# A change to a kernel

A Trainium2 kernel in raw Bass. Each change is traced through the code before it is run; then its result is given, and at the end why.

## The inputs

From the reference program:

~~~python
kernel_name = 'mk_gnn_resnorm_d1_gnn_r32_4e9b6c'
_drawn_inputs = setup_inputs
def setup_inputs(seed: int=0):
    np.random.seed(seed)
    _w = jnp.asarray
    def _rec_inputs():
        import jax
        import jax.numpy as jnp
        _gk = jax.random.key(seed)
        x = -0.000202 + 1 * jax.random.normal(jax.random.fold_in(_gk, 1), (3125, 128), jnp.float32)
        _s = jax.random.randint(jax.random.fold_in(_gk, 2), (25000,), 0, 3125, jnp.int32)
        _d = jax.random.randint(jax.random.fold_in(_gk, 3), (25000,), 0, 3125, jnp.int32)
        _loop = jnp.arange(3125, dtype=jnp.int32)
        src = jnp.concatenate([_s, _d, _loop])
        dst = jnp.concatenate([_d, _s, _loop])
        _o = jnp.argsort(dst, stable=True)
        src = src[_o]
        dst = dst[_o]
        edge_attr_128 = -8.513e-05 + 0.999844 * jax.random.normal(jax.random.fold_in(_gk, 12), (53125, 128), jnp.float32)
        return (x, src, dst, edge_attr_128)
    x, src, dst, edge_attr_128 = _rec_inputs()
    def _L0_gnn_setup():
        import jax, jax.numpy as jnp
        import numpy as np
        N_NODES = 50000
        N_EDGES = 20000
        EMB = 128
        BN_EPS = 1e-05
        key = jax.random.key(seed)
        ks = jax.random.split(key, 8)
        node_feat = jax.random.normal(ks[0], (N_NODES, EMB), dtype=jnp.float32)
        edge_feat = jax.random.normal(ks[1], (N_EDGES, EMB), dtype=jnp.float32)
        src = jax.random.randint(ks[2], (N_EDGES,), 0, N_NODES, dtype=jnp.int64)
        dst = jax.random.randint(ks[3], (N_EDGES,), 0, N_NODES, dtype=jnp.int64)
        eps = jnp.zeros((1,), dtype=jnp.float32)
        W1 = jax.random.normal(ks[4], (EMB, 2 * EMB), dtype=jnp.float32) * (1.0 / np.sqrt(EMB))
        b1 = jnp.zeros((2 * EMB,), dtype=jnp.float32)
        gamma = jnp.ones((2 * EMB,), dtype=jnp.float32)
        beta = jnp.zeros((2 * EMB,), dtype=jnp.float32)
        W2 = jax.random.normal(ks[5], (2 * EMB, EMB), dtype=jnp.float32) * (1.0 / np.sqrt(2 * EMB))
        b2 = jnp.zeros((EMB,), dtype=jnp.float32)
        return {'node_feat': node_feat, 'edge_feat': edge_feat, 'src': src, 'dst': dst, 'eps': eps, 'W1': W1, 'b1': b1, 'gamma': gamma, 'beta': beta, 'W2': W2, 'b2': b2}
    _L0_gnn_all = _L0_gnn_setup()
    _L0_gnn_in = {k: v for k, v in _L0_gnn_all.items() if k in ('eps', 'W1', 'b1', 'gamma', 'beta', 'W2', 'b2')}
    del _L0_gnn_all
    return {'x': x, 'src': src, 'dst': dst, 'edge_attr_128': edge_attr_128, 'L0_gnn_eps': _L0_gnn_in['eps'], 'L0_gnn_W1': _L0_gnn_in['W1'], 'L0_gnn_b1': _L0_gnn_in['b1'], 'L0_gnn_gamma': _L0_gnn_in['gamma'], 'L0_gnn_beta': _L0_gnn_in['beta'], 'L0_gnn_W2': _L0_gnn_in['W2'], 'L0_gnn_b2': _L0_gnn_in['b2']}
def setup_inputs(seed=0):
    import zlib
    import numpy as np
    out = dict(_drawn_inputs(seed))
    spreads = {'L0_gnn_b1': (0.0, 0.1),
     'L0_gnn_gamma': (1.0, 0.2),
     'L0_gnn_beta': (0.0, 0.1),
     'L0_gnn_b2': (0.0, 0.1)}
    factors = {}
    for name, (base, spread) in spreads.items():
        noise = np.random.default_rng([zlib.crc32(name.encode()), seed]).standard_normal(out[name].shape)
        drawn = base * np.exp(spread * noise) if base else spread * noise
        out[name] = jnp.asarray(drawn.astype(out[name].dtype))
    for name, factor in factors.items():
        out[name] = (out[name] * factor).astype(out[name].dtype)
    return out
~~~

## The kernel

This version passes the check below. Parts that the changes do not touch are left out, as marked.

~~~python
from contextlib import ExitStack
import concourse.bass as bass
from concourse import mybir
ALU = mybir.AluOpType
ACT = mybir.ActivationFunctionType
AX_X = mybir.AxisListType.X
F32 = mybir.dt.float32
F16 = mybir.dt.float16
BF16 = mybir.dt.bfloat16
I32 = mybir.dt.int32
P = 128
BANK = 512
LN_EPS = 1e-5
BN_EPS = 1e-5
ROWS = 2
GROUP = P * ROWS
WIN = 20
CHUNK = 3
STEPS_A = 12
ORDER = "CCGCGCCGCGCCGCGG"
LAG = 2
A_C = ORDER.count("C")
A_G = ORDER.count("G")
FILLS = ((3, 5), (5, 8), (8, 10), (10, 12))
B_C = 4
HALF = 4
RING = 4
RING_C = 3
SPARE = 72
PAD = 8192
PARTS = 3
def gnn_layer(nc, x, src, dst, edge, eps, w1, b1, gamma, beta, w2, b2, out):
    N, D = x.shape
    E = src.shape[0]
    H = w1.shape[1]
    HH = H // P
    NT = -(-N // P)
    NL = N - (NT - 1) * P
    NB = -(-N // BANK)
    Q = -(-E // (2 * GROUP))
    QW = 2 * GROUP
    QL = E - (Q - 1) * QW
    G = 2 * Q
    GL = E - (G - 1) * GROUP
    T = G * ROWS
    GC = STEPS_A * A_C
    GF = A_G
    CHUNKS = A_C // CHUNK
    STEP_W = A_C + A_G
    WA = GF
    WB = WA + STEPS_A * STEP_W
    GB = GC + GF + STEPS_A * A_G
    TILES = [-(-NT // (hi - lo)) for lo, hi in FILLS]
    NT_C = max(n * (hi - lo) for n, (lo, hi) in zip(TILES, FILLS))
    STARTS = [0] + [2 * ((lo * A_C * GROUP * N // E - SPARE // 2) // 2) for lo, hi in FILLS]
    CNT = 2 * -(-(-(-(GC - 1) * GROUP * N // E) + SPARE // 2 + WIN) // 2)
    SIZES = [hi - lo for lo, hi in zip(STARTS, STARTS[1:] + [CNT])]
    EARLY = list(range(STARTS[-1] // BANK))
    PLAIN = list(range(-(-CNT // BANK), NB - 1))
    BLOCKS = EARLY + PLAIN + list(range(len(EARLY), PLAIN[0])) + [NB - 1]
    LAST = 3
    KEYS = NT * WIN
    HJ = 2 * ROWS
    assert D == P and H == HH * P and GL > 0 and Q <= P and 4 * Q <= BANK and QW - QL <= GL
    assert A_G < G - GB < 2 * HALF + 2 and KEYS <= BANK and max(SIZES) <= BANK and NT == 4 * (NB - 1) + 1
    assert A_C == CHUNKS * CHUNK and A_C % RING_C == 0 and STEP_W % RING == 0 and HALF < A_G and RING_C < RING
    assert STEPS_A % 2 == 0 and ORDER[0] == "C" and CHUNKS > 1
    assert max(TILES) <= STEP_W and FILLS[-1][1] == STEPS_A and NT <= B_C * (G - GB - 1)
    place_c = [p for p in range(STEP_W) if ORDER[p] == "C"]
    place_g = [p for p in range(STEP_W) if ORDER[p] == "G"]
    def halves(n):
        return (0, HALF), (HALF, n)
    def width(b):
        return min(BANK, N - b * BANK)
    def rows_of(t):
        return NL if t == NT - 1 else P
    x_main = x[0:(NT - 1) * P, :].rearrange("(t p) d -> p t d", p=P)
    out_v = out[0:(NT - 1) * P, :].rearrange("(t p) d -> p t d", p=P)
    with ExitStack() as ctx:
        def sb(name, shape, dt=F32):
            return ctx.enter_context(nc.sbuf_tensor(name, shape, dt))
        def sem(name):
            return ctx.enter_context(nc.semaphore(name))
        big = sb("big", [P, NT_C * CNT // 2])
        at = [0]
        def part(n):
            v = big[:, at[0]:at[0] + n]
            at[0] += n
            assert at[0] <= NT_C * CNT // 2
            return v
        cnt = big[:, :].bitcast(F16).rearrange("p (t n) -> p t n", t=NT_C)
        cnt32 = big[:, :].rearrange("p (t n) -> p t n", t=NT_C)
        hT = part(HH * N).rearrange("p (h n) -> p h n", h=HH)
        oN = part(NT * D).rearrange("p (t d) -> p t d", d=D)
        hit_all = part(NB * BANK).rearrange("p (b n) -> p b n", b=NB)
        msg = part(ROWS * D).rearrange("p (j d) -> p j d", d=D)
        at[0] = 0
        srcf, dstf, dstm, keyf, lof = (part(QW)[0:Q, :] for _ in range(5))
        hiq, loq = (part(QW)[0:Q, :].bitcast(I32) for _ in range(2))
        xr = part(NT * D).rearrange("p (t d) -> p t d", d=D)
        T_SET = -(-at[0] // (CNT // 2))
        at[0] = 0
        xN = sb("xN", [P, NT, D])
        xp = sb("xp", [P, NT_C, PARTS, D], BF16)
        aggT = sb("aggT", [P, N + WIN])
        w1_sb = sb("w1_sb", [P, H])
        w2_sb = sb("w2_sb", [P, HH, D])
        col = sb("col", [P, 3, HH])
        row = sb("row", [1, D + 1])
        ones = sb("ones", [P, P])
        zeros = sb("zeros", [P, P])
        diff = sb("diff", [P, P])
        ident = sb("ident", [P, P])
        iota_w = sb("iota_w", [P, HALF * ROWS, WIN])
        iota_k = sb("iota_k", [P, KEYS], F16)
        iota_b = sb("iota_b", [P, BANK])
        b2e = sb("b2e", [P, D + 1])
        srcq = sb("srcq", [Q, QW], I32)
        dstq = sb("dstq", [Q, QW], I32)
        ends = sb("ends", [Q, 4])
        endd = sb("endd", [Q, 4, Q])
        low = sb("low", [P, G])
        high = sb("high", [P, G])
        lowi = sb("lowi", [P, G], I32)
        firsts_a = sb("firsts_a", [1, (STEPS_A + 1) * STEP_W], I32)
        gaps = sb("gaps", [P, 3, G])
        most = sb("most", [P, 4])
        TESTS = 8 + len(FILLS)
        bad = sb("bad", [P, TESTS + 1])
        tick = sb("tick", [P, 4])
        wide = sb("wide", [P, 1], I32)
        dcol = sb("dcol", [P, Q, HJ])
        rel = sb("rel", [P, T + 2 * HALF])
        key = sb("key", [P, T])
        nlo = sb("nlo", [P, Q, HJ])
        srci = sb("srci", [P, Q, HJ], I32)
        idx = sb("idx", [P, 2, A_G * ROWS], I32)
        ebuf = sb("ebuf", [P, CHUNKS, CHUNK, ROWS * D])
        erest = sb("erest", [P, CHUNKS, CHUNK, ROWS * D])
        elast = sb("elast", [P, CHUNKS, CHUNK, ROWS * D], BF16)
        egat = sb("egat", [P, A_G, ROWS * D])
        grow = sb("grow", [P, ROWS, D])
        hit = sb("hit", [P, CHUNKS, CHUNK * ROWS, WIN], BF16)
        hit_f = sb("hit_f", [P, A_G, ROWS, WIN])
        hit_k = sb("hit_k", [P, RING_C, ROWS, KEYS], F16)
        far = sb("far", [P, ROWS, P], F16)
        hit_l = sb("hit_l", [P, RING_C, ROWS, P], F16)
        bst = sb("bst", [P, HH, NB, 6])
        bag = sb("bag", [P, HH, 2])
        sd = sb("sd", [P, HH])
        rsd = sb("rsd", [P, HH])
        scl = sb("scl", [P, HH])
        ms = sb("ms", [P, HH])
        sft = sb("sft", [P, HH])
        epsc = sb("epsc", [P, 2])
        rl = sb("rl", [P, 2, BANK])
        lst = sb("lst", [P, NT, 6])
        lag = sb("lag", [P, NT, 2])
        lsd = sb("lsd", [P, NT])
        lrs = sb("lrs", [P, NT])
        lnb = sb("lnb", [P, NT])
        warm = sb("warm", [1, 1])
        ps = ctx.enter_context(nc.psum_tensor("ps", [P, 8, BANK], F32))
        SUMS = RING
        dst_loaded = sem("dst_loaded")
        src_loaded = sem("src_loaded")
        x_loaded = sem("x_loaded")
        x_padded = sem("x_padded")
        weights_loaded = sem("weights_loaded")
        tail_loaded = sem("tail_loaded")
        constants_made = sem("constants_made")
        ident_made = sem("ident_made")
        src_padded = sem("src_padded")
        dst_rows_made = sem("dst_rows_made")
        src_rows_made = sem("src_rows_made")
        src_clipped = sem("src_clipped")
        ends_found = sem("ends_found")
        ends_spread = sem("ends_spread")
        ends_shared = sem("ends_shared")
        rows_turned = sem("rows_turned")
        b2_shared = sem("b2_shared")
        b2_ready = sem("b2_ready")
        low_steps = sem("low_steps")
        lowi_made = sem("lowi_made")
        firsts_ordered = sem("firsts_ordered")
        tests_made = sem("tests_made")
        turned_copied = sem("turned_copied")
        slots_made = sem("slots_made")
        path_known = sem("path_known")
        x_turned = sem("x_turned")
        x_scaled = sem("x_scaled")
        x_parts_made = sem("x_parts_made")
        pads_zeroed = sem("pads_zeroed")
        x_rest_made = sem("x_rest_made")
        x_b2_added = sem("x_b2_added")
        indices_staged = sem("indices_staged")
        chunk_hits_made = sem("chunk_hits_made")
        half_hits_made = sem("half_hits_made")
        key_hits_made = sem("key_hits_made")
        window_summed = sem("window_summed")
        window_added = sem("window_added")
        counts_made = sem("counts_made")
        counts_stored = sem("counts_stored")
        first_counts_added = sem("first_counts_added")
        sums_complete = sem("sums_complete")
        block_multiplied = sem("block_multiplied")
        block_added = sem("block_added")
        gen_edges_loaded = sem("gen_edges_loaded")
        gather_released = sem("gather_released")
        gen_rows_gathered = sem("gen_rows_gathered")
        gen_indices_staged = sem("gen_indices_staged")
        gen_messages_made = sem("gen_messages_made")
        gen_hits_made = sem("gen_hits_made")
        gen_products_made = sem("gen_products_made")
        zeros_made = sem("zeros_made")
        hidden_made = sem("hidden_made")
        hidden_stored = sem("hidden_stored")
        hidden_stats_made = sem("hidden_stats_made")
        hidden_moments_made = sem("hidden_moments_made")
        deviation_made = sem("deviation_made")
        scale_steps = sem("scale_steps")
        table_warmed = sem("table_warmed")
        relu_half0_made = sem("relu_half0_made")
        half1_scaled = sem("half1_scaled")
        relu_half1_made = sem("relu_half1_made")
        rows_made = sem("rows_made")
        row_stats_made = sem("row_stats_made")
        row_moments_made = sem("row_moments_made")
        row_deviations_made = sem("row_deviations_made")
        row_inverses_made = sem("row_inverses_made")
        row_shifts_made = sem("row_shifts_made")
        rows_normalised = sem("rows_normalised")
        rows_written = sem("rows_written")
        slot_gathered = [sem(f"slot_gathered{k}") for k in range(A_G)]
        distances_made = sem("distances_made")
        place_hits_made = sem("place_hits_made")
        edge_rest_made = sem("edge_rest_made")
        edge_parts_made = sem("edge_parts_made")
        chunk_loaded = [sem(f"chunk_loaded{a}") for a in range(CHUNKS)]
        slot_loaded = [sem(f"slot_loaded{k}") for k in range(A_G)]
        def load_firsts(eng, name, i):
            regs = [eng.alloc_register(f"{name}{n}") for n in range(STEP_W)]
            eng.load(regs, firsts_a[0:1, bass.ds(i * STEP_W, STEP_W)])
            return [nc.snap(r, donate=True, min_val=0, max_val=CNT - WIN if ORDER[(n - LAG) % STEP_W] == "C" else N - 1)
                    for n, r in enumerate(regs)]
        def upper(v):
            return v.bitcast(BF16).rearrange("p (c two) -> p c two", two=2)[:, :, 1]
# ... lines 248 to 255 left out
        def _(sp):
# ... lines 257 to 262 left out
            def chunk(c, a):
                sp.dma_start(ebuf[:, a, :, :], edge_g[:, bass.ds(c * CHUNK, CHUNK), :]).then_inc(chunk_loaded[a], 16)
            def slot(g, k):
                sp.dma_start(egat[:, k, :], edge_g[:, bass.ds(g, 1), :].rearrange("p a c -> p (a c)")
                             ).then_inc(slot_loaded[k], 16)
# ... lines 268 to 274 left out
                def group(g):
                    sp.dma_start(ebuf[:, 0, 0, :], edge_g[:, g, :]).then_inc(gen_edges_loaded, 16)
# ... lines 277 to 288 left out
            with sp.Else():
# ... lines 290 to 305 left out
                for n in range(G - 1 - GB):
                    k = n % A_G
                    sp.wait_ge(window_summed, WB - STEP_W + place_g[k] + 1 if n == k else WB + k + 1)
                    slot(GB + n, k)
                k = (G - 1 - GB) % A_G
# ... lines 311 to 315 left out
            for b in range(NB):
                t0, t1 = 4 * b, min(4 * b + 4, NT)
                sp.wait_ge(rows_normalised, t1)
                if t1 < NT:
                    sp.dma_start(out_v[:, t0:t1, :], oN[:, t0:t1, :]).then_inc(rows_written, 16)
                else:
                    sp.dma_start(out[(NT - 1) * P:N, :], oN[0:NL, NT - 1, :]).then_inc(rows_written, 16)
            sp.wait_ge(rows_written, 16 * NB)
        @block.gpsimd
        def _(pool):
            nc.gpsimd.memset(xN[:, NT - 1, :], 0.0).then_inc(x_padded, 1)
            nc.gpsimd.iota(diff[:, :], [[1, P]], base=0, channel_multiplier=-1,
                           allow_small_or_imprecise_dtypes=True).then_inc(constants_made, 1)
            nc.gpsimd.memset(ones[:, :], 1.0).then_inc(constants_made, 1)
            nc.gpsimd.iota(iota_w[:, :, :], [[0, HALF * ROWS], [1, WIN]], base=0, channel_multiplier=0,
                           allow_small_or_imprecise_dtypes=True).then_inc(constants_made, 1)
            nc.gpsimd.iota(iota_k[:, :], [[1, KEYS]], base=0, channel_multiplier=0,
                           allow_small_or_imprecise_dtypes=True).then_inc(constants_made, 1)
            nc.gpsimd.iota(iota_b[:, :], [[1, BANK]], base=0, channel_multiplier=0,
                           allow_small_or_imprecise_dtypes=True).then_inc(constants_made, 1)
            pool.wait_ge(path_known, 1)
            flag = pool.value_load(wide[0:1, 0:1], min_val=0, max_val=1)
            src_c = srci[:, :, :].rearrange("p q k -> p (q k)")
            def gather(to, ix, op=ALU.bypass):
                pool.sem_inc(gather_released, 1)
                return nc.gpsimd.indirect_dma_start(to, None, x[:, :], bass.IndirectOffsetOnAxis(ap=ix, axis=0),
                                                    compute_op=op)
            with pool.If(flag != 0):
                with pool.Fori(0, G) as g:
                    pool.wait_ge(gen_messages_made, g * 2)
                    nc.gpsimd.tensor_copy(idx[:, 0, 0:ROWS], src_c[:, bass.ds(g * ROWS, ROWS)]).then_inc(gen_indices_staged, 1)
                    pool.wait_ge(gen_indices_staged, g + 1)
                    for j in range(ROWS):
                        gather(grow[:, j, :], idx[:, 0, j:j + 1]).then_inc(gen_rows_gathered, 16)
                    pool.wait_ge(gen_rows_gathered, g * 32 + 32)
            with pool.Else():
                def fetch(s, a, n):
                    nc.gpsimd.tensor_copy(idx[:, a, 0:n * ROWS],
                                          src_c[:, bass.ds(s * (A_G * ROWS) + GC * ROWS, n * ROWS)]
                                          ).then_inc(indices_staged, 1)
                    pool.wait_ge(indices_staged, s + 1)
                    for k in range(n):
                        pool.wait_ge(slot_loaded[k], s * 16 + 16)
                        for j in range(ROWS):
                            m = k * ROWS + j
                            gather(egat[:, k, j * D:(j + 1) * D], idx[:, a, m:m + 1],
                                   ALU.add).then_inc(slot_gathered[k], 16)
                def fetched(s):
                    for k in range(A_G):
                        pool.wait_ge(slot_gathered[k], s * (16 * ROWS) + 16 * ROWS)
                for a in range(2):
                    fetch(a, a, A_G)
                with pool.Fori(1, (STEPS_A + 2) // 2) as i:
                    for a in range(2):
                        fetched(i * 2 + (a - 2))
                        fetch(i * 2 + a, a, A_G)
                fetched(STEPS_A)
                fetch(STEPS_A + 2, 0, G - GB - A_G)
            pool.wait_ge(x_turned, NB)
            pool.wait_ge(x_parts_made, 1)
            pool.wait_ge(x_rest_made, 1)
            pool.wait_ge(b2_ready, 2)
            nc.gpsimd.tensor_tensor(xN[:, :, :], xN[:, :, :], b2e[:, 0:D].unsqueeze(1).to_broadcast([P, NT, D]),
                                    ALU.add).then_inc(x_b2_added, 1)
        @block.scalar
        def _(act):
            act.dma_start(xN[:, 0:NT - 1, :], x_main).then_inc(x_loaded, 16)
            act.wait_ge(x_padded, 1)
            act.dma_start(xN[0:NL, NT - 1, :], x[(NT - 1) * P:N, :]).then_inc(x_loaded, 16)
            act.dma_start(row[0:1, 0:D], b2.unsqueeze(0)).then_inc(weights_loaded, 16)
            act.dma_start(row[0:1, D:D + 1], eps.unsqueeze(0)).then_inc(weights_loaded, 16)
            act.dma_start(w1_sb[:, :], w1).then_inc(weights_loaded, 16)
            act.dma_start(w2_sb[:, :, :], w2.rearrange("(h p) d -> p h d", p=P)).then_inc(weights_loaded, 16)
            for k, v in enumerate((b1, gamma, beta)):
                act.dma_start(col[:, k, :], v.rearrange("(h p) -> p h", p=P),
                              allow_slow_non_contiguous=True).then_inc(weights_loaded, 16)
            act.wait_ge(constants_made, 2)
            nc.scalar.activation(warm[0:1, 0:1], ones[0:1, 0:1], ACT.Sqrt).then_inc(table_warmed, 1)
            act.wait_ge(src_loaded, 32)
            act.wait_ge(src_padded, 1)
            nc.scalar.activation(srcf, srcq[:, :], ACT.Relu).then_inc(src_clipped, 1)
            nc.scalar.activation(dstm, srcq[:, :], ACT.Relu, scale=-1.0).then_inc(src_clipped, 1)
            act.wait_ge(x_loaded, 32)
            nc.scalar.activation(xp[:, 0:NT, 0, :], hi_x, ACT.Copy).then_inc(x_parts_made, 1)
            act.wait_ge(b2_ready, 2)
            for b in range(NB):
                act.wait_ge(x_turned, b + 1)
                nc.scalar.activation(aggT[:, b * BANK:b * BANK + width(b)], ps[:, b % 2, 0:width(b)], ACT.Copy,
                                     scale=b2e[:, D:D + 1]).then_inc(x_scaled, 1)
            act.wait_ge(x_rest_made, 1)
            nc.scalar.activation(xp[:, 0:NT, 1, :], hi_r, ACT.Copy).then_inc(x_parts_made, 1)
            act.wait_ge(path_known, 1)
            flag = act.value_load(wide[0:1, 0:1], min_val=0, max_val=1)
            with act.If(flag == 0):
                def places(c, r, made):
                    for j in range(ROWS):
                        if j == 0:
                            act.wait_ge(place_hits_made, made)
                        last = nc.scalar.activation(far[:, j, :], iota_k[:, 0:P], ACT.Abs,
                                                    bias=nlo_c[:, bass.ds(c * ROWS + j, 1)])
                    last.then_inc(distances_made, 1)
                    act.wait_ge(distances_made, made)
                    nc.scalar.activation(hit_l[:, r, :, :], far[:, :, :], ACT.Relu, bias=ones[:, 0:1],
                                         scale=-1.0).then_inc(place_hits_made, 1)
                def store(i, m, first):
                    act.wait_ge(counts_made, i * A_C + (m + 1 + RING_C))
                    act.wait_ge(counts_stored, i * A_C + (m + 1))
                    nc.scalar.activation(cnt[:, 0:NT, bass.ds(first + 1, WIN - 1)],
                                         ps[:, m % RING_C, 0:KEYS].rearrange("p (t n) -> p t n", n=WIN)[:, :, 1:WIN],
                                         ACT.Copy).then_inc(counts_stored, 1)
                nlo_c = nlo[:, :, :].rearrange("p q k -> p (q k)")
                act.wait_ge(slots_made, 5)
                for c in range(RING_C - 1):
                    places(c, c, c + 1)
                act.wait_ge(firsts_ordered, STEP_W)
                with act.Fori(0, STEPS_A) as i:
                    firsts = load_firsts(act, "first_act", i)
                    for m in range(A_C):
                        if m >= 1:
                            store(i, m - 1, firsts[place_c[m - 1] + LAG])
                        act.wait_ge(counts_made, i * A_C + (m + RING_C))
                        places(i * A_C + (m + RING_C - 1), (m + RING_C - 1) % RING_C, i * A_C + (m + RING_C))
                    store(i, A_C - 1, firsts[place_c[A_C - 1] + LAG])
            act.wait_ge(x_parts_made, PARTS)
            for n in range(NB * HH):
                b, h = BLOCKS[n // HH], n % HH
                act.wait_ge(hidden_made, n + 1)
                nc.scalar.activation(hT[:, h, b * BANK:b * BANK + width(b)], ps[:, n % RING_C, 0:width(b)],
                                     ACT.Identity, bias=col[:, 0, h:h + 1]).then_inc(hidden_stored, 1)
            act.wait_ge(hidden_moments_made, HH)
            nc.scalar.activation(sd[:, :], bag[:, :, 1], ACT.Sqrt, bias=epsc[:, 0:1]).then_inc(deviation_made, 1)
            act.wait_ge(scale_steps, 4)
            for b in range(NB):
                hb = hT[:, 0, b * BANK:b * BANK + width(b)]
                nc.scalar.activation(hb, hb, ACT.Relu, scale=scl[:, 0:1], bias=sft[:, 0:1]).then_inc(relu_half0_made, 1)
            for b in range(NB + 1):
                if b < NB:
                    t0, t1 = 4 * b, min(4 * b + 4, NT)
                    r = rows_of(t1 - 1)
                    act.wait_ge(row_moments_made, t1)
                    nc.scalar.activation(lsd[0:r, t0:t1], lag[0:r, t0:t1, 1], ACT.Sqrt,
                                         bias=epsc[0:r, 1:2]).then_inc(row_deviations_made, 1)
                if b > 0:
                    t0, t1 = 4 * b - 4, min(4 * b, NT)
                    r = rows_of(t1 - 1)
                    act.wait_ge(row_shifts_made, b)
                    for t in range(t0, t1):
                        k = (t - t0) * D
                        nc.scalar.activation(oN[0:r, t, :], ps[0:r, (b + 3) % 8, k:k + D], ACT.Identity,
                                             scale=lrs[0:r, t:t + 1], bias=lnb[0:r, t:t + 1]).then_inc(rows_normalised, 1)
        @block.tensor
        def _(pe):
            pe.wait_ge(constants_made, 2)
            pe.wait_ge(ends_spread, 4)
            nc.tensor.matmul(ps[:, 2, 0:4 * Q], ones[0:Q, :], endd[:, :, :].rearrange("q k r -> q (k r)"),
                             start=True, stop=True).then_inc(ends_shared, 1)
            pe.wait_ge(ident_made, 1)
            for n, (a, need, count) in enumerate(((srcf, src_clipped, 1), (dstm, dst_rows_made, 2), (keyf, dst_rows_made, 3), (lof, src_rows_made, 3))):
                pe.wait_ge(need, count)
                v = a.rearrange("q (h p j) -> q h j p", h=2, j=ROWS)
                for k in range(HJ):
                    last = nc.tensor.transpose(ps[:, 3 + n, k * Q:(k + 1) * Q], v[:, k // ROWS, k % ROWS, :],
                                               ident[0:Q, 0:Q])
                last.then_inc(rows_turned, 1)
            pe.wait_ge(weights_loaded, 112)
            nc.tensor.matmul(ps[:, 7, 0:D + 1], ones[0:1, :], row[0:1, :], start=True, stop=True).then_inc(b2_shared, 1)
            pe.wait_ge(x_loaded, 32)
            for b in range(NB):
                if b >= 2:
                    pe.wait_ge(x_scaled, b - 1)
                for t in range(4 * b, min(4 * b + 4, NT)):
                    r = rows_of(t)
                    k = (t - 4 * b) * P
                    last = nc.tensor.transpose(ps[:, b % 2, k:k + r], xN[0:r, t, :], ident[0:r, 0:r])
                last.then_inc(x_turned, 1)
            pe.wait_ge(path_known, 1)
            flag = pe.value_load(wide[0:1, 0:1], min_val=0, max_val=1)
            pe.wait_ge(x_scaled, NB)
            pe.wait_ge(zeros_made, 1)
            pe.wait_ge(slots_made, 5)
            FIRST_H = len(EARLY) * HH
            def hidden(n0, n1):
                for n in range(n0, n1):
                    b, h = BLOCKS[n // HH], n % HH
                    pe.wait_ge(sums_complete, n // HH + 1)
                    if n >= RING_C:
                        pe.wait_ge(hidden_stored, n - RING_C + 1)
                    nc.tensor.matmul(ps[:, n % RING_C, 0:width(b)], w1_sb[:, h * P:(h + 1) * P],
                                     aggT[:, b * BANK:b * BANK + width(b)], start=True,
                                     stop=True).then_inc(hidden_made, 1)
            with pe.If(flag != 0):
                pe.wait_ge(constants_made, 5)
                for b in range(NB):
                    last = nc.tensor.matmul(ps[:, b, :], zeros[:, :], iota_b[:, :], start=True, stop=False,
                                            skip_group_check=True)
                last.then_inc(gen_products_made, 1)
                with pe.Fori(0, G) as g:
                    for j in range(ROWS):
                        pe.wait_ge(gen_hits_made, g * ROWS + j + 1)
                        for b in range(NB):
                            last = nc.tensor.matmul(ps[:, b, :], msg[:, j, :], hit_all[:, b, :], start=False,
                                                    stop=False, skip_group_check=True)
                        last.then_inc(gen_products_made, 1)
                for b in range(NB):
                    last = nc.tensor.matmul(ps[:, b, :], zeros[:, :], iota_b[:, :], start=False, stop=True,
                                            skip_group_check=True)
                last.then_inc(gen_products_made, 1)
                pe.wait_ge(sums_complete, NB)
                hidden(0, FIRST_H)
            with pe.Else():
                def gathered(w, bank, k, landed):
                    pe.wait_ge(window_added, w + 1)
                    pe.wait_ge(slot_gathered[k], landed)
                    for j in range(ROWS):
                        last = nc.tensor.matmul(ps[:, SUMS + bank, 0:WIN], egat[:, k, j * D:(j + 1) * D],
                                                hit_f[:, k, j, :], start=(j == 0), stop=(j == ROWS - 1))
                    last.then_inc(window_summed, 1)
                def multiply(t, f, first=False, done=False):
                    for n in range(PARTS):
                        last = nc.tensor.matmul(ps[:, RING_C, 0:SIZES[f]],
                                                xp[:, bass.ds(t, 1), n, :].rearrange("p a d -> p (a d)"),
                                                cnt[:, bass.ds(t, 1), STARTS[f]:STARTS[f] + SIZES[f]
                                                    ].rearrange("p a n -> p (a n)"),
                                                start=(first and n == 0), stop=(done and n == PARTS - 1),
                                                skip_group_check=True)
                    if done:
                        last.then_inc(block_multiplied, 1)
                for k in range(GF):
                    if k % HALF == 0:
                        pe.wait_ge(half_hits_made, k // HALF + 1)
                    gathered(k, k % RING, k, 16 * ROWS)
                def step_a(i, f=None, first=False):
                    for w in range(STEP_W):
                        n = i * STEP_W + (WA + w)
                        bank = (WA + w) % RING
                        t = -1 if f is None else w - STEP_W + TILES[f] if first else w
                        if first and t == 0:
                            pe.wait_ge(first_counts_added, i * A_C + RING_C)
                            if f:
                                pe.wait_ge(block_added, f)
# ... lines 556 to 571 left out
                        for j in range(ROWS):
# ... lines 573 to 575 left out
                            for q, e in enumerate(parts):
                                last = nc.tensor.matmul(ps[:, SUMS + bank, 0:WIN], e, hit[:, a, (m % CHUNK) * ROWS + j, :],
                                                        start=(j == 0 and q == 0),
                                                        stop=(j == ROWS - 1 and q == PARTS - 1))
                        last.then_inc(window_summed, 1)
                        pe.wait_ge(key_hits_made, i * A_C + (m + 1))
                        pe.wait_ge(place_hits_made, i * A_C + (m + 2))
                        pe.wait_ge(first_counts_added, i * A_C + (m + 1))
                        for j in range(ROWS):
                            last = nc.tensor.matmul(ps[:, m % RING_C, 0:KEYS], hit_l[:, m % RING_C, j, :],
                                                    hit_k[:, m % RING_C, j, :], start=(j == 0), stop=(j == ROWS - 1))
                        last.then_inc(counts_made, 1)
                with pe.Fori(0, FILLS[0][0]) as i:
                    step_a(i)
# ... lines 590 to 595 left out
                for n in range(G - GB):
                    w = WB + n
                    k = n % A_G
                    if n == 1:
                        pe.wait_ge(first_counts_added, GC + RING_C)
                        pe.wait_ge(block_added, len(FILLS))
                    if n > 0:
# ... lines 603 to 619 left out
            for b in range(NB):
                pe.wait_ge(relu_half0_made, b + 1)
                pe.wait_ge(relu_half1_made, b + 1)
                for t in range(4 * b, min(4 * b + 4, NT)):
                    r = rows_of(t)
                    k = (t - 4 * b) * P
                    for h in range(HH):
                        last = nc.tensor.matmul(ps[0:r, (b + 4) % 8, k:k + D], hT[:, h, t * P:t * P + r], w2_sb[:, h, :],
                                                start=False, stop=(h == HH - 1), skip_group_check=True)
                last.then_inc(rows_made, 1)
        @block.vector
        def _(dve):
            nc.vector.memset(srcq[:, :], -1).then_inc(src_padded, 1)
            nc.vector.memset(zeros[:, :], 0.0).then_inc(zeros_made, 1)
            dve.wait_ge(constants_made, 1)
            nc.vector.tensor_scalar(ident[:, :], diff[:, :], 0.0, None, ALU.is_equal).then_inc(ident_made, 1)
            nc.vector.memset(rel[:, T:T + 2 * HALF], -1.0).then_inc(slots_made, 1)
# ... lines 637 to 670 left out
            for k, (v, edge_v, op) in enumerate(((most[:, 0:1], WIN, ALU.is_ge), (most[:, 1:2], 1, ALU.is_lt),
                                                 (most[:, 2:3], 0, ALU.is_lt), (most[:, 3:4], WIN, ALU.is_ge),
                                                 (low[:, 0:1], 1, ALU.is_ge), (end_c, CNT - WIN + 1, ALU.is_ge),
                                                 (end_c, CNT - SPARE - WIN, ALU.is_lt)) + tuple(
                    (low[:, lo * A_C:lo * A_C + 1], STARTS[f + 1], ALU.is_lt) for f, (lo, hi) in enumerate(FILLS)) + (
                    (low[:, G - LAST:G - LAST + 1], (NB - 1) * BANK, ALU.is_lt),)):
                nc.vector.tensor_scalar(bad[:, k:k + 1], v, float(edge_v), None, op).then_inc(tests_made, 1)
# ... lines 678 to 722 left out
            dve.wait_ge(slots_made, 5)
            dve.wait_ge(constants_made, 5)
            flag = dve.value_load(wide[0:1, 0:1], min_val=0, max_val=1)
            with dve.If(flag != 0):
                dc = dcol[:, :, :].rearrange("p q k -> p (q k)")
                with dve.Fori(0, G) as g:
                    dve.wait_ge(gen_edges_loaded, g * 16 + 16)
                    dve.wait_ge(gen_rows_gathered, g * 32 + 32)
                    for j in range(ROWS):
                        dve.wait_ge(gen_products_made, g * ROWS + (j + 1))
                        nc.vector.tensor_tensor(msg[:, j, :], ebuf[:, 0, 0, j * D:(j + 1) * D], grow[:, j, :],
                                                ALU.add).then_inc(gen_messages_made, 1)
                        for b in range(NB):
                            last = nc.vector.tensor_scalar(hit_all[:, b, :], iota_b[:, :], float(b * BANK),
                                                           dc[:, bass.ds(g * ROWS + j, 1)], ALU.add, ALU.is_equal)
                        dve.wait_ge(gen_messages_made, g * ROWS + (j + 1))
                        last.then_inc(gen_hits_made, 1)
                dve.wait_ge(gen_products_made, G * ROWS + 2)
                for b in range(NB):
                    v = aggT[:, b * BANK:b * BANK + width(b)]
                    nc.vector.tensor_tensor(v, v, ps[:, b, 0:width(b)], ALU.add).then_inc(sums_complete, 1)
            with dve.Else():
                def hits(g, to, n):
                    r = rel[:, bass.ds(g * ROWS, n * ROWS)]
                    return nc.vector.tensor_tensor(to, iota_w[:, 0:n * ROWS, :],
                                                   r.unsqueeze(2).to_broadcast([P, n * ROWS, WIN]), ALU.is_equal)
                def hits_c(c, a):
                    hits(c * CHUNK, hit[:, a, :, :], CHUNK).then_inc(chunk_hits_made, 1)
                def hits_g(g, half, n):
                    k0, k1 = halves(n)[half]
                    hits(g + k0, hit_f[:, k0:k1, :, :].rearrange("p k j n -> p (k j) n"), k1 - k0).then_inc(half_hits_made, 1)
                def hits_k(c, r):
                    for j in range(ROWS):
                        last = nc.vector.tensor_scalar(hit_k[:, r, j, :], iota_k[:, :], key[:, bass.ds(c * ROWS + j, 1)],
                                                       None, ALU.is_equal)
                    last.then_inc(key_hits_made, 1)
                def flat(v):
                    return v.rearrange("p k d -> p (k d)")
                def rest_c(a, landed):
                    dve.wait_ge(chunk_loaded[a], landed)
                    e = flat(ebuf[:, a, :, :])
                    nc.vector.tensor_tensor(flat(erest[:, a, :, :]), e, upper(e), ALU.subtract).then_inc(edge_rest_made, 1)
                def last_c(a, made):
                    e = flat(erest[:, a, :, :])
                    dve.wait_ge(edge_rest_made, made)
                    nc.vector.tensor_tensor(flat(elast[:, a, :, :]), e, upper(e), ALU.subtract).then_inc(edge_parts_made, 1)
                def add_to(first, w, bank):
                    dve.wait_ge(window_summed, w + 1)
                    dve.wait_ge(window_added, w + RING)
                    v = aggT[:, bass.ds(first, WIN)]
                    nc.vector.tensor_tensor(v, v, ps[:, SUMS + bank, 0:WIN], ALU.add).then_inc(window_added, 1)
                def add_window(w, bank, g):
                    add_to(dve.value_load(lowi[0:1, bass.ds(g, 1)], min_val=0, max_val=N - 1), w, bank)
                def add_first(c, r, first):
                    dve.wait_ge(counts_stored, c + 2)
                    v = cnt[:, 0:NT, bass.ds(first, 1)]
                    nc.vector.tensor_tensor(v, v, ps[:, r, 0:KEYS].rearrange("p (t n) -> p t n", n=WIN)[:, :, 0:1],
                                            ALU.add).then_inc(first_counts_added, 1)
# ... lines 781 to 785 left out
                for w in range(STEP_W):
                    if ORDER[w] == "C":
                        m = place_c.index(w)
                        to, of = rows_a[:, 0:STEPS_A, w + LAG], lowi[0:1, 0:GC].rearrange("p (i m) -> p i m", m=A_C)[:, :, m]
                    elif w < STEP_W - LAG:
                        k = place_g.index(w)
                        to, of = rows_a[:, 0:STEPS_A, w + LAG], lowi[0:1, g0:GB].rearrange("p (i k) -> p i k", k=A_G)[:, :, k]
                    else:
                        k = place_g.index(w)
                        to = rows_a[:, :, w + LAG - STEP_W]
# ... lines 796 to 804 left out
                nc.vector.memset(tick[:, 3:4], 0.0).then_inc(counts_stored, 1)
                nc.vector.memset(tick[:, 0:1], 0.0).then_inc(place_hits_made, 1)
                for c in range(2):
                    hits_k(c, c)
                dve.wait_ge(x_parts_made, PARTS)
                nc.vector.memset(cnt32[:, 0:T_SET, 0:1], 0.0).then_inc(first_counts_added, RING_C)
                nc.vector.memset(cnt32[:, 0:T_SET, (CNT - SPARE) // 2:CNT // 2], 0.0).then_inc(counts_made, RING_C)
                for k in range(HALF, GF - LAG):
                    add_window(k, k % RING, GC + k)
                def add_block(f, done):
                    dve.wait_ge(block_multiplied, sum(hi - lo for lo, hi in FILLS[:f + 1]) + f // len(FILLS))
                    dve.wait_ge(window_added, done)
                    v = aggT[:, STARTS[f]:STARTS[f] + SIZES[f]]
                    nc.vector.tensor_tensor(v, v, ps[:, RING_C, 0:SIZES[f]], ALU.add).then_inc(block_added, 1)
                def step_a(i, name):
                    for w in range(STEP_W):
                        if ORDER[w] == "C":
                            m = place_c.index(w)
                            dve.wait_ge(counts_made, i * A_C + (m + RING_C))
                            hits_k(i * A_C + (m + 2), (m + 2) % RING_C)
                        if w == 0:
                            rest_c(1, i * 16 + 16)
                            firsts = load_firsts(dve, name, i)
                        add_to(firsts[w], i * STEP_W + (WA + w - LAG), (WA + w - LAG) % RING)
                        if w == LAG:
                            hits_g(i * A_G + g0, 1, A_G)
                        if ORDER[w] == "G":
# ... lines 832 to 834 left out
                            if w >= STEP_W - LAG:
                                m = A_C + w - STEP_W
                                add_first(i * A_C + m, m % RING_C, firsts[place_c[m] + LAG])
                            continue
                        if m >= LAG:
                            add_first(i * A_C + (m - LAG), (m - LAG) % RING_C, firsts[place_c[m - LAG] + LAG])
                        a = m // CHUNK + 1
                        c = i * CHUNKS + a
# ... lines 843 to 914 left out
_INS = ["x", "src", "dst", "edge_attr_128", "L0_gnn_eps", "L0_gnn_W1", "L0_gnn_b1", "L0_gnn_gamma",
        "L0_gnn_beta", "L0_gnn_W2", "L0_gnn_b2"]
def kernel(**inputs):
# ... lines 918 to 923 left out
    for name in _INS:
        a = _np.ascontiguousarray(inputs[name])
        arrays[f"in_{name}_dram"] = a
        args.append(nc.dram_tensor(f"in_{name}_dram", a.shape, _mybir.dt.from_np(a.dtype), kind="ExternalInput").ap())
    out = nc.dram_tensor("out_0_dram", tuple(inputs["x"].shape), _mybir.dt.float32, kind="ExternalOutput").ap()
# ... lines 929 to 932 left out
~~~

## The check

Each version is built for the chip and then run in the instruction-level simulator with its race detector on. The run must end, and the outputs must be finite and agree with the reference within bounds. A version can fail by a data race, a semaphore race, a deadlock, NaN or inf, wrong values, a read of memory that it has not written, or a refusal by the build. The simulator fills memory that was never written with NaN and refuses most reads of bytes that still belong to an earlier tile.

## Change 1, to the kernel above

~~~diff
--- before.py
+++ after.py
@@ -94,6 +94,7 @@
         oN = part(NT * D).rearrange("p (t d) -> p t d", d=D)
         hit_all = part(NB * BANK).rearrange("p (b n) -> p b n", b=NB)
         msg = part(ROWS * D).rearrange("p (j d) -> p j d", d=D)
+        grow = part(ROWS * D).rearrange("p (j d) -> p j d", d=D)
         at[0] = 0
         srcf, dstf, dstm, keyf, lof = (part(QW)[0:Q, :] for _ in range(5))
         hiq, loq = (part(QW)[0:Q, :].bitcast(I32) for _ in range(2))
@@ -139,11 +140,10 @@
         erest = sb("erest", [P, CHUNKS, CHUNK, ROWS * D])
         elast = sb("elast", [P, CHUNKS, CHUNK, ROWS * D], BF16)
         egat = sb("egat", [P, A_G, ROWS * D])
-        grow = sb("grow", [P, ROWS, D])
         hit = sb("hit", [P, CHUNKS, CHUNK * ROWS, WIN], BF16)
         hit_f = sb("hit_f", [P, A_G, ROWS, WIN])
         hit_k = sb("hit_k", [P, RING_C, ROWS, KEYS], F16)
-        far = sb("far", [P, ROWS, P], F16)
+        far = sb("far", [P, RING_C, ROWS, P], F16)
         hit_l = sb("hit_l", [P, RING_C, ROWS, P], F16)
         bst = sb("bst", [P, HH, NB, 6])
         bag = sb("bag", [P, HH, 2])
@@ -407,15 +407,14 @@
             act.wait_ge(path_known, 1)
             flag = act.value_load(wide[0:1, 0:1], min_val=0, max_val=1)
             with act.If(flag == 0):
-                def places(c, r, made):
+                def distances(c, r):
                     for j in range(ROWS):
-                        if j == 0:
-                            act.wait_ge(place_hits_made, made)
-                        last = nc.scalar.activation(far[:, j, :], iota_k[:, 0:P], ACT.Abs,
+                        last = nc.scalar.activation(far[:, r, j, :], iota_k[:, 0:P], ACT.Abs,
                                                     bias=nlo_c[:, bass.ds(c * ROWS + j, 1)])
                     last.then_inc(distances_made, 1)
-                    act.wait_ge(distances_made, made)
-                    nc.scalar.activation(hit_l[:, r, :, :], far[:, :, :], ACT.Relu, bias=ones[:, 0:1],
+                def places(c, r):
+                    act.wait_ge(distances_made, c + 1)
+                    nc.scalar.activation(hit_l[:, r, :, :], far[:, r, :, :], ACT.Relu, bias=ones[:, 0:1],
                                          scale=-1.0).then_inc(place_hits_made, 1)
                 def store(i, m, first):
                     act.wait_ge(counts_made, i * A_C + (m + 1 + RING_C))
@@ -426,15 +425,22 @@
                 nlo_c = nlo[:, :, :].rearrange("p q k -> p (q k)")
                 act.wait_ge(slots_made, 5)
                 for c in range(RING_C - 1):
-                    places(c, c, c + 1)
+                    distances(c, c)
+                for c in range(RING_C - 1):
+                    places(c, c)
                 act.wait_ge(firsts_ordered, STEP_W)
                 with act.Fori(0, STEPS_A) as i:
-                    firsts = load_firsts(act, "first_act", i)
                     for m in range(A_C):
-                        if m >= 1:
+                        c = i * A_C + (m + RING_C - 1)
+                        r = (m + RING_C - 1) % RING_C
+                        act.wait_ge(place_hits_made, i * A_C + (m + 1))
+                        distances(c, r)
+                        if m == 0:
+                            firsts = load_firsts(act, "first_act", i)
+                        else:
                             store(i, m - 1, firsts[place_c[m - 1] + LAG])
                         act.wait_ge(counts_made, i * A_C + (m + RING_C))
-                        places(i * A_C + (m + RING_C - 1), (m + RING_C - 1) % RING_C, i * A_C + (m + RING_C))
+                        places(c, r)
                     store(i, A_C - 1, firsts[place_c[A_C - 1] + LAG])
             act.wait_ge(x_parts_made, PARTS)
             for n in range(NB * HH):
~~~

### Trace

1. The diff, hunk by hunk.
 - `grow` becomes a `part(ROWS * D)` of `big`, after `msg`.
 - The separate `sb("grow", ...)` goes, and `far` grows from `[P, ROWS, P]` to `[P, RING_C, ROWS, P]`, F16.
 - `places(c, r, made)` splits into `distances(c, r)`, which writes `far[:, r]` and increments `distances_made`, and `places(c, r)`, which reads `far[:, r]`, writes `hit_l[:, r]` and increments `place_hits_made`. The wait `act.wait_ge(place_hits_made, made)` leaves the helper.
 - The prologue runs two distances, then two places, with no wait on `place_hits_made`. The loop waits `place_hits_made >= i*A_C + (m + 1)`, runs distances, then the register load or `store`, then the wait on `counts_made`, then places.

2. Space. `grow` held 2*128*4 = 1024 bytes per partition. `far` goes from 2*128*2 = 512 to 1536 bytes, so SBUF is level.
 Inside `big`: N = 3125, NT = 25, NB = 7, HH = 2. A_C = 9, A_G = 7, GC = 108. NT_C = max(26, 27, 26, 26) = 27. CNT: 107*256/17 rounds up to 1612; plus 36 plus 20 gives 1668. The buffer has 27*834 = 22518 words. The parts take 6250 + 3200 + 3584 + 256 = 13290, and `grow` ends at 13546. The assert in `part` holds.

3. Does `grow` in `big` overwrite something live? Words 13290 to 13545 lie in `cnt`, and beyond the setup parts, which end at 7*512 + 3200 = 6784. `hT`, `oN`, `hit_all` and `msg` end before it. `grow` is written and read only under `flag != 0`, whereas the gather and counting code uses `cnt` only under `flag == 0`. Any early zeroing of `cnt` is in omitted lines; the gather itself follows `pool.wait_ge(path_known, 1)`. The shape `[P, ROWS, D]` is unchanged, so `grow[:, j, :]` stays legal. Nothing printed fails here.

4. Read after write on `far`. `places(c, r)` waits `distances_made >= c + 1`. Only ACT increments it, once per distances call, on the second activation. The Trainium skill calls the ScalarE queue strict FIFO. In the prologue the waits are 1 and 2; at i = 0, m = 0, c = 2 and the wait is 3; at i = 11, m = 8, c = 109 and it is 110. Each count reaches its own distances call. Column 109*2 + 1 = 219 lies inside the 416 of `nlo_c`. Closed.

5. Write after read on `far`. Slots go 0, 1, then (m + 2) % 3; 9 is a multiple of 3, so the ring continues over steps. `distances(c)` overwrites what `places(c - 3)` read. The loop wait is c - 1. With the tick of 1 included, that means c - 2 finished places, numbers 0 to c - 3: enough. Without the tick, it means numbers 0 to c - 2: also enough. The bytes of `far` are safe either way.

6. Write after read on `hit_l`. `places(c, r)` follows `act.wait_ge(counts_made, i * A_C + (m + RING_C))`. At m = 3 the wait is 6, three from the vector memset and three from PE, so product 2, the last reader of slot 2, is finished before place 5 writes it. At m = 0, i = 0 it is 3 and slot 2 has no earlier reader. The former order had the same pairing. Closed.

7. Can the new order block? Distances 2 waits for 1 on `place_hits_made`, which place 0 alone can supply. `store(i, m - 1)` needs product m - 1, which needs place m - 1, already issued in an earlier trip. Distances depends only on older places. No cycle appears. The operands remain ACT activations on SBUF with a `[P, 1]` bias.

8. The semaphore `place_hits_made` has two incrementers. VectorE runs `nc.vector.memset(tick[:, 0:1], 0.0).then_inc(place_hits_made, 1)`, and ACT increments in `places`. Before the change, the first ACT call waited for `made` = 1 before its own increment. Only the tick could supply that 1, so the tick always preceded place 0, and value k + 1 meant exactly tick plus k places.

9. Does another line still put the tick before place 0? ACT reaches place 0 after `path_known`, `slots_made >= 5`, and `distances_made >= 1`. The last is ACT's own. The `slots_made` increments need not follow the tick: DVE itself waits `dve.wait_ge(slots_made, 5)` before it enters the Else branch where the tick is issued. `firsts_ordered >= STEP_W` comes after both ACT places, and its producers are not shown to follow the tick. The removed wait was therefore the only visible ordering edge.

10. Now the consumers. PE waits `place_hits_made >= i * A_C + (m + 2)`, which is 2 for the first product. Formerly this meant tick and place 0. Now the value 2 can be place 0 plus place 1 with the tick outstanding, or tick plus place 0. ACT's wait for 1 at m = 0 can likewise be met by the tick or by place 0. The late position of the tick makes this concrete: it sits after DVE's ordering of the first rows, while ACT issues its two places straight after `slots_made`.

11. Is the data harmed? With either set place 0 is finished, and at a later m both sets contain places 0 to m, so `hit_l` is read after its write. Numbers would come out right. This fault is of the semaphore: two engines increment it in no fixed order while a wait depends on a partial total. `counts_stored` shows the protected form: `store` waits for m + 1 = 1, the tick's increment, before ACT first adds to it.

12. `counts_made` also mixes DVE and PE. The PE's product 2 needs place 2, which ACT makes only after `counts_made >= 3`; PE alone can offer at most 2 before that, so DVE's increment is always in that total. This waits on a determined set, unlike `place_hits_made`.

13. Forecast. Space, `far`, `hit_l` and progress all close. What remains is the lost edge between the tick and ACT's first increment, which lets different increments meet the waits for 1 and 2. A semaphore race on `place_hits_made` is expected to be reported first; the remaining chance of a pass rests on omitted lines ordering the two or on the detector accepting a harmless swap.

Verdict before the run: it fails with a semaphore race (chance of passing: 21 in 100).

### Result

The version failed with a data race.

~~~text
RaceCondition: Single-core race (core 0)
READ(iota_k) without proper synchronization with prior op WRITE(iota_k) which is Pool instruction #10, but this READ is only synchronized with Pool instructions through #8.
Prior Instruction I-285 :  PL Iota out=[dt.float16@iota_k_set:[[500, 128], [1, 500]]] pattern=[[1, 500]] base=0 channel_multiplier=0  update:S[constants_made]++1
Current Instruction I-737 : ACT Activation wait:S[slots_made]>=5 out=[dt.float16@far_set:[[768, 128], [1, 128]]] in=[dt.float16@iota_k_set:[[500, 128], [1, 128]], dt.float32@nlo_set:[[416, 128], [1, 1]], 1, 0] func=ActivationFunctionType.Abs 
~~~

## Trying a fix

The message names ACT's first `far` activation (I-737), which reads `iota_k` while Pool's iota of it (I-285, Pool #10) is covered only through #8. That iota makes the fourth `constants_made` increment. ACT itself waits only for 2, and `slots_made >= 5` does not cover it. DVE waits `constants_made >= 5` before entering the branch that issues the tick on `place_hits_made`, so the old `place_hits_made >= 1` before the first distances carried that edge. The change dropped it from `distances` and from the prologue; step 9 noticed the lost wait but followed only the semaphore. A repair must put that wait before distances 0. There it orders `iota_k` and also the tick against ACT's first increment, whereas waiting for `constants_made` alone would cure just the former.

~~~diff
--- before.py
+++ after.py
@@ -425,4 +425,5 @@
                 nlo_c = nlo[:, :, :].rearrange("p q k -> p (q k)")
                 act.wait_ge(slots_made, 5)
+                act.wait_ge(place_hits_made, 1)
                 for c in range(RING_C - 1):
                     distances(c, c)
~~~

Only the tick can supply the 1 before ACT's first place, so `iota_k` is complete, and PE's wait for 2 means tick plus place 0. Later, m + 1 covers places 0 to m - 1, exactly the last reader of the `far` slot overwritten. The tick does not depend on any new ACT work, so no cycle appears. The remaining risk is place 1 no longer waiting for place 0, and `grow` beside left-out zeroing of `cnt`; both weigh little. Chance of passing: 88 in 100.

The patched version passed the check.

The run confirms that the restored edge closes the reported race and that no other fault shows on this input; the patched version was not run on a chip. It cures the fault and gives up one overlap: distances 0 and 1 again wait for the tick, while later distances keep their place. The "must" in the try is too strict: a wait for `constants_made >= 4` before distances 0, with the wait for the tick only before place 0, would order both as well. The failing run was in ACT's `flag == 0` branch, so `grow` in `big` was not exercised. The risk that the try names, a zeroing of `cnt` beside `grow`, is a guess at left-out lines.

## Why change 1 failed

The rule comes from the Trainium skill's architecture page: engines run in parallel and only semaphores order them. A read therefore needs a chain of waits back to its writer, even for a constant made once at the start.

Before the change, the wait for the tick supplied that chain, because VectorE issues the tick after its own wait on all the constants. On a chip the changed read is equally unordered and could return stale bytes. Pool issues the iota early, so damage there is likely rare.

The trace in hindsight. Step 9 is true of the tick but stopped short. It called the removed wait "the only visible ordering edge", but asked only what that edge did for the tick and the semaphore. Step 4 checked only `far` and the column of `nlo_c`. No step asked who writes `iota_k` or which wait covers it.

Step 13 is false: it said that what remained was the lost edge between the tick and ACT's first increment, although the read of `iota_k` had lost its ordering too. It therefore predicted a semaphore race where the first failure was a data race.

Step 10 is false about PE, and step 13 repeats this for the wait for 2. Before its first wait on `place_hits_made`, PE waits for `key_hits_made` to reach 1, and VectorE issues the first `hits_k` after the tick. The tick is therefore always in PE's total, and the value 2 means tick plus place 0.

The tick is still unordered against ACT's places 0 and 1 and against ACT's wait for 1 at i = 0, m = 0. From m = 1 on, ACT's earlier wait on `counts_made` covers the tick. The checker's reaction to that first wait is not known, because the simulator stopped earlier. The patched version lacks that fault as well: ACT waits for the tick before its first distances, and so before its first `places`. The sizes in steps 2 and 3 and the counts in steps 5 to 7 hold on recount.

To carry over. When a change removes or moves a wait, list every operand that the following instructions read or write, constants included. For each read find a remaining order after its writer, and for each write an order after the earlier reads and writes of those bytes. A wait on one semaphore may have carried another engine's earlier wait.
